# A change to a kernel

A Trainium2 kernel in raw Bass. Each change is traced through the code before it is run; then its result is given, and at the end why.

## The inputs

From the reference program:

~~~python
kernel_name = 'mk_gnn_resnorm_d4_gnn_r32_4e3367'
~~~

The reference program's inputs, by name, type and shape:

~~~text
x: float32 [3125, 128]
src: int32 [103125]
dst: int32 [103125]
edge_attr_32: float32 [103125, 32]
edge_type_50: int32 [103125]
L0_gnn_W: float32 [128, 128]
L0_gnn_att_src: float32 [4, 32]
L0_gnn_att_dst: float32 [4, 32]
L0_gnn_bias: float32 [128]
L0_gnn_bn_gamma: float32 [128]
L0_gnn_bn_beta: float32 [128]
L0_gnn_ln_gamma: float32 [128]
L0_gnn_ln_beta: float32 [128]
L0_gnn_res_W: float32 [128, 128]
L0_gnn_res_b: float32 [128]
L0_gnn_bnres_gamma: float32 [128]
L0_gnn_bnres_beta: float32 [128]
L1_gnn_W: float32 [128, 128]
L1_gnn_b: float32 [128]
L1_gnn_gamma: float32 [128]
L1_gnn_beta: float32 [128]
L2_gnn_bases: float32 [4, 128, 128]
L2_gnn_comps: float32 [50, 4]
L2_gnn_alpha: float32 [50, 1]
L3_gnn_W1: float32 [160, 256]
L3_gnn_b1: float32 [256]
L3_gnn_g1: float32 [256]
L3_gnn_be1: float32 [256]
L3_gnn_W2: float32 [256, 128]
L3_gnn_b2: float32 [128]
L3_gnn_Wu: float32 [256, 128]
L3_gnn_bu: float32 [128]
L3_gnn_gu: float32 [128]
L3_gnn_beu: float32 [128]
~~~

## The kernel

This version passes the check below. Parts that the changes do not touch are left out, as marked.

~~~python
from contextlib import ExitStack
import concourse.bass as bass
from concourse import mybir
F32 = mybir.dt.float32
BF16 = mybir.dt.bfloat16
F16 = mybir.dt.float16
I32 = mybir.dt.int32
ALU = mybir.AluOpType
ACT = mybir.ActivationFunctionType
AX_X = mybir.AxisListType.X
ENG = mybir.EngineType
P = 128
N, E, D = 3125, 103125, 128
HEADS, HC = 4, 32
EDIM, HID = 32, 256
REL, BASES = 50, 4
NT = -(-N // P)
LAST = N - (NT - 1) * P
NPAD = NT * P
PAD_NODE = NPAD - 1
ET = -(-E // P)
SLOTS = ET + NT - 1
SG = -(-SLOTS // P)
SPAD = SG * P
RING = 10
HALF = RING // 2
ITER = SLOTS // RING
assert ITER * RING == SLOTS
RING3 = 3 * RING
# ... lines 30 to 38 stand in the diff
ACC_ROWS = NPAD + P
BIG = 1e30
EPS = 1e-5
STAGES = ["slots_made", "base_max", "att_made", "rows_made", "base_scale", "a_zeros", "edge_values",
# ... lines 43 to 45 left out
STAGE = {name: n + 1 for n, name in enumerate(STAGES)}
VECS = ["att_src", "att_dst", "bias", "bn_g", "bn_b", "ln_g", "ln_b", "res_b", "bnres_g", "bnres_b",
        "b_l1", "g_l1", "be_l1", "bu", "gu", "beu"]
def gnn_stack(nc, x, src_t, dst_t, typ_t, attr_t, W0, resW, vec, W1T, bases, comps, alpha, W1x, W1e, b1, g1, be1,
              W2, b2, Wu, out):
    with ExitStack() as ctx:
        def sb(name, shape, dt=F32):
            return ctx.enter_context(nc.sbuf_tensor(name, shape, dt))
        def sem(name):
            return ctx.enter_context(nc.semaphore(name))
        events = {}
        def ev(name):
            if name not in events:
# ... lines 59 to 65 stand in the diff
        X = sb("X", [P, NT, D])
        H = sb("H", [P, NT, D])
        ACCB = sb("ACCB", [P, NT * COLS3])
# ... lines 69 to 75 stand in the diff
        ARENA = sb("ARENA", [P, SPAD * 21])
        def carve(buf, at, *dims):
            n = 1
            for d in dims:
                n *= d
            names = "abcd"[:len(dims)]
            return buf[:, at:at + n].rearrange("p (" + " ".join(names) + ") -> p " + " ".join(names),
                                               **dict(zip(names[1:], dims[1:])))
        AS = carve(ARENA, 0, SPAD, 4)
        ADAS = carve(ARENA, SPAD * 4, SPAD, 8)
        EXF = carve(ARENA, SPAD * 12, SPAD, 9)
# ... lines 87 to 97 stand in the diff
        FIRSTC = T12[:, SPAD * 4:SPAD * 5]
# ... lines 99 to 115 stand in the diff
        MSG2 = carve(ACCB, MS * P, 2, MS, P)
        SRCH = ARENA[:, l2r + 8 * P:l2r + 8 * P + SPAD // 2].bitcast(F16)
# ... lines 118 to 120 left out
        HC3 = carve(ARENA, l3r, RING3, HID)
        ZB = carve(ARENA, l3r + RING3 * HID, MS, HID)
# ... lines 123 to 132 stand in the diff
        iotab = sb("iotab", [P, P], BF16)
        pcol = sb("pcol", [P, 1])
        trashcol = sb("trashcol", [P, 2])
        ident = sb("ident", [P, P])
        identb = sb("identb", [P, P], BF16)
        identh = sb("identh", [P, P], F16)
        tri = sb("tri", [P, P])
        ones = sb("ones", [P, P])
# ... lines 141 to 151 left out
        coefb = sb("coefb", [REL, 3, BASES], BF16)
# ... lines 153 to 155 left out
        W2T = carve(ARENA, SPAD * 20, 2, D)
# ... lines 157 to 163 stand in the diff
        jcol = sb("jcol", [P, SG])
        slots = sb("slots", [P, 3, SG])
# ... lines 166 to 172 left out
        istage = sb("istage", [P, 2, HALF], I32)
        GR = sb("GR", [P, RING, D])
        A3 = GR[:, :, :]
        OH = sb("OH", [P, MS, P])
# ... lines 177 to 179 left out
        WIDE = ctx.enter_context(nc.psum_tensor("WIDE", [P, 7 * 512], F32))
        LASTB = ctx.enter_context(nc.psum_tensor("LASTB", [P, 512], F32))
# ... lines 182 to 187 stand in the diff
            return v.unsqueeze(1).broadcast_to([P, NT, v.shape[-1]])
        def over_features(v, n=D):
            return v.unsqueeze(2).broadcast_to([P, v.shape[1], n])
        landed = [sem(f"gather_landed{q}") for q in range(RING)]
        attr_landed = [sem(f"attr_landed{q}") for q in range(RING)]
        weights_loaded = sem("weights_loaded")
        stage_done = sem("stage_done")
# ... lines 195 to 215 left out
        def fills3(i, q):
            return i * (RING3 // RING) + (q // RING + 1)
        def tile_registers(engine, i, ahead=0, step=RING):
            return nc.values_load_multi_w_load_instructions(
                ttab[0:1, 1, bass.ds(i * step + ahead, RING)], engines=[engine], min_val=0, max_val=NT - 1,
                skip_runtime_bounds_check_because="the slot table is clamped to the node tiles when it is made")[1]
        @block.sync
        def _(sp):
            def store_nodes(table, tile):
                return sp.dma_start(table.rearrange("(t p) f -> p t f", p=P), tile)
# ... lines 226 to 241 left out
            sp.wait_ge(stage_done, STAGE["slots_made"])
            for k in range(2):
                sp.dma_start(slot_dram[k].rearrange("(g p) a -> p (g a)", p=P), sloti[:, k, :]).then_inc(ev("slots_stored"), 16)
            sp.wait_ge(ev("slots_stored"), 32)
# ... lines 246 to 259 stand in the diff
            for k, dst in enumerate([T1, T2, ACC1, ACC1B, H[:, :, :]]):
                sp.dma_start(dst, acc_dram[k][0:NPAD, :].rearrange("(t p) f -> p t f", p=P)).then_inc(ev("acc_loaded"), 16)
            sp.wait_ge(stage_done, STAGE["p_made"])
            store_nodes(p_dram, PN).then_inc(ev("p_stored"), 16)
            sp.wait_ge(stage_done, STAGE["l3_ready"])
            with sp.Fori(0, ITER) as i:
                tiles = nc.values_load_multi_w_load_instructions(
# ... lines 267 to 277 left out
        def _(pool):
# ... lines 279 to 287 left out
            for k, table in enumerate((dst_t, src_t, typ_t)):
                for g in range(SG):
                    pool.indirect_dma_start(RI[:, k, g, :], None, table[:, :],
                                            bass.IndirectOffsetOnAxis(ap=sloti[:, 0, g:g + 1], axis=0)
# ... lines 292 to 326 stand in the diff
            with pool.Fori(0, ITER) as i:
                for h in range(2):
                    for q in range(h * HALF, (h + 1) * HALF):
                        pool.wait_ge(landed[q], i * 16 + base)
# ... lines 331 to 340 left out
            for q in range(RING):
                pool.wait_ge(landed[q], base + ITER * 16)
            pool.sem_inc(ev("scatters_done"), 1)
            pool.wait_ge(stage_done, STAGE["x3_made"])
            clear_sums()
# ... lines 346 to 352 stand in the diff
                h, k = divmod(c, HALF)
                if k == 0:
                    for b in range(c, c + HALF):
                        pool.wait_ge(landed[b], (fills3(i, q) - 1) * 16 + base)
# ... lines 357 to 365 left out
        def _(pe):
# ... lines 367 to 392 left out
            for n, (arr, b) in enumerate([(DL, 2), (SR, 4), (TR, 0), (HI, 2), (LO, 4)]):
# ... lines 394 to 396 left out
                for g in range(SG):
                    last = pe.transpose(WIDE[:, b * 512 + g * P:b * 512 + (g + 1) * P], arr[:, g, :], ident[:, :])
                last.then_inc(ev("column_turned"), 1)
# ... lines 400 to 434 stand in the diff
                    pe.wait_ge(ev("as_row_copied"), hd - 1)
                for g in range(SG):
# ... lines 437 to 455 left out
            for n in range(HEADS + 1):
                if n >= 2:
                    pe.wait_ge(ev("max_copied"), n - 1)
                for g in range(SG):
# ... lines 460 to 474 stand in the diff
            pe.wait_ge(ev("l0_xt2_copied"), 1)
            project(ACC1, resWs[:, :]).then_inc(ev("l0_res"), 1)
            node_sums(H, 3)
            node_sums(H, 4)
            pe.wait_ge(stage_done, STAGE["x1_made"])
            transpose_nodes(X).then_inc(ev("l1_xt"), 1)
# ... lines 481 to 518 stand in the diff
            transpose_nodes(T1).then_inc(ev("l2_xt"), 1)
# ... lines 520 to 543 left out
            ts = tile_registers(ENG.PE, 0)
# ... lines 545 to 608 left out
        def _(act):
            link = Chain(act, act_step)
            devs = [0]
            def copy(dst, src):
                return act.activation(dst, src, ACT.Copy)
            def deviation(n):
                devs[0] += 1
                act.wait_ge(var_ready, devs[0])
# ... lines 617 to 637 stand in the diff
            act.activation(EXF[:, :, 0:HEADS], ADAS[:, :, 0:HEADS], ACT.Exp).then_inc(ev("ex"), 1)
            act.wait_ge(stage_done, STAGE["loop_argument"])
            act.activation(SMN[:, 1, :, :], SMN[:, 0, :, :], ACT.Exp).then_inc(ev("loop_ex"), 1)
# ... lines 641 to 648 left out
            copy(T1, NODES).then_inc(ev("l1_xt_copied"), 1)
            act.sem_inc(ev("l1_coefs_copied"), 1)
            with act.Fori(0, ITER) as i:
                for h in range(2):
# ... lines 653 to 663 stand in the diff
            act.wait_ge(ev("l2_xt"), 1)
            copy(T2, NODES).then_inc(ev("l2_xt_copied"), 1)
# ... lines 666 to 689 left out
            with act.Fori(0, ITER) as i:
                for q in range(RING):
# ... lines 692 to 698 stand in the diff
            act.wait_ge(ev("l3_xt"), 1)
            copy(T1, NODES).then_inc(ev("l3_xt_copied"), 1)
            act.wait_ge(ev("w2_turned"), 1)
            copy(W2T.rearrange("p k f -> p (k f)"), WIDE[:, 0:2 * P]).then_inc(ev("w2t_copied"), 1)
# ... lines 703 to 708 left out
            def copy_edge_part(i, q):
                j = i * RING3 + q
                act.wait_ge(ev("l3_edge_part"), j + 1 + RING)
                act.wait_ge(ev("l3_scaled"), j + 1)
# ... lines 713 to 719 stand in the diff
            def gelu_step(i, q):
# ... lines 721 to 742 left out
        def _(v):
# ... lines 744 to 749 left out
            def tt(out, a, b, op):
                return v.tensor_tensor(out, a, b, op)
            def ts1(out, a, s, op, s2=None, op2=None):
                if op2 is None:
                    return v.tensor_scalar(out, a, s, None, op)
                return v.tensor_scalar(out, a, s, s2, op, op2)
# ... lines 756 to 838 left out
            link(v.scalar_tensor_tensor(out=LO, in0=HI, scalar=-float(P), in1=SR, op0=ALU.mult, op1=ALU.add))
            for g in range(SG):
# ... lines 841 to 848 stand in the diff
            link(ts1(wsum[0:1, 1:2], wsum[0:1, 1:2], 2.0 ** -100, ALU.max))
# ... lines 850 to 856 left out
            link(ts1(coef[:, 0:BASES], coef[:, 0:BASES], wsum[0:REL, 2:3], ALU.mult))
            for part in range(3):
# ... lines 859 to 890 stand in the diff
            link(ts1(AT, FIRST.unsqueeze(2).broadcast_to([P, SG, HEADS, P]), BIG, ALU.mult, -BIG, ALU.add))
# ... lines 892 to 940 left out
            for n in range(HEADS + 1):
                v.wait_ge(ev("max_turned"), n + 1)
                b = (n % 2) * 1024
                dst = MT[:, :, n] if n < HEADS else FIRSTC
# ... lines 945 to 956 left out
            def add_sums(name, acc, q, j, t, credit, banks=tuple(range(MS))):
                v.wait_ge(ev(name + "_sums"), j + 1 + credit)
# ... lines 959 to 988 stand in the diff
            link(tt(SMN[:, 3, :, :], ADN[:, :, 4:8], ADN[:, :, 0:4], ALU.add))
            link(leaky(SMN[:, 3, :, :], SMN[:, 3, :, :]))
# ... lines 991 to 1002 stand in the diff
            layer_norm(T1, T1)
            affine(T1, V("ln_g"), V("ln_b"))
            v.wait_ge(ev("l0_res"), 1)
# ... lines 1006 to 1018 left out
            v.wait_ge(ev("l1_h"), 1)
# ... lines 1020 to 1069 stand in the diff
            affine(T1, V("g_l1"), V("be_l1"))
            link(v.scalar_tensor_tensor(out=X[:, :, :], in0=X[:, :, :], scalar=2.0, in1=T1, op0=ALU.mult, op1=ALU.add))
# ... lines 1072 to 1125 left out
            for t in range(NT):
                v.wait_ge(ev("l3_p"), t + 1)
                tt(PN[:, t, :], bank(t % 4, HID), B1[:, :], ALU.add).then_inc(ev("l3_p_copied"), 1)
            v.wait_ge(ev("l3_p_copied"), NT)
# ... lines 1130 to 1136 stand in the diff
            made("l3_ready")
            def inverse(i, q, n):
                at = q % RING3
# ... lines 1140 to 1177 left out
            def add_step(i, q):
                if q % RING == 0:
                    tiles[:] = tile_registers(ENG.DVE, i, q, RING3)
                if exists(i, q + 2):
# ... lines 1182 to 1187 stand in the diff
                norm(0, q)
            steps3(v, add_step)
            v.wait_ge(ev("l3_sums_added"), SLOTS + MS)
# ... lines 1191 to 1212 left out
        return nc.dram_tensor(name, a.shape, mybir.dt.from_np(a.dtype), kind="ExternalInput").ap()
# ... lines 1214 to 1248 left out
~~~

## The check

Each version is built for the chip and then run in the instruction-level simulator with its race detector on. The run must end, and the outputs must be finite and agree with the reference within bounds. A version can fail by a data race, a semaphore race, a deadlock, NaN or inf, wrong values, a read of memory that it has not written, or a refusal by the build. The simulator fills memory that was never written with NaN and refuses most reads of bytes that still belong to an earlier tile.

## Change 1, to the kernel above

~~~diff
--- before.py
+++ after.py
@@ -30,9 +30,7 @@
 ITER3 = SLOTS // RING3 - 1
 EDGE_AHEAD, COPY_AHEAD, SQUARES_AHEAD = 23, 22, 16
 INV_STEPS, INV_FROM = 12, 5
-L1_BANKS = (0, 1, 5, 6, 7)
 MS = 5
-COLS0 = D + 2 * HEADS + 1
 COLS3 = HID + 1
 NACC = 5
 TRASH = NPAD
@@ -59,7 +57,7 @@
                 events[name] = sem(name)
             return events[name]
         h_dram = nc.dram_tensor("h_dram", (NPAD, D), F32, kind="Internal").ap()
-        as_dram = nc.dram_tensor("as_dram", (NPAD, HEADS), F32, kind="Internal").ap()
+        rows_dram = [nc.dram_tensor(f"rows_dram{k}", (SPAD * P,), F16 if k == 2 else BF16, kind="Internal").ap() for k in range(3)]
         p_dram = nc.dram_tensor("p_dram", (NPAD, HID), F32, kind="Internal").ap()
         slot_dram = [nc.dram_tensor(f"slot_dram{k}", (SPAD, 1), I32, kind="Internal").ap() for k in range(2)]
         acc_dram = [nc.dram_tensor(f"acc_dram{k}", (ACC_ROWS, D), F32, kind="Internal").ap() for k in range(NACC)]
@@ -69,7 +67,6 @@
         T12 = sb("T12", [P, SPAD * 8])
         T1 = T12[:, 0:NT * D].rearrange("p (t f) -> p t f", f=D)
         T2 = T12[:, NT * D:2 * NT * D].rearrange("p (t f) -> p t f", f=D)
-        ACC0 = ACCB[:, 0:NT * COLS0].rearrange("p (t f) -> p t f", f=COLS0)
         ACC1 = ACCB[:, 0:NT * D].rearrange("p (t f) -> p t f", f=D)
         ACC1B = ACCB[:, NT * D:2 * NT * D].rearrange("p (t f) -> p t f", f=D)
         ACC3 = ACCB[:, :].rearrange("p (t f) -> p t f", f=COLS3)
@@ -87,11 +84,16 @@
         DR, SR, TR, DL, HI, LO, VALID, FIRST = [carve(ARENA, SPAD * (12 + k), SG, P) for k in range(8)]
         RI = T12[:, 0:3 * SPAD].bitcast(I32).rearrange("p (k g l) -> p k g l", k=3, l=P)
         HII = T12[:, 3 * SPAD:4 * SPAD].bitcast(I32).rearrange("p (g l) -> p g l", l=P)
-        HIC, LOC = ACCB[:, 0:SPAD], ACCB[:, SPAD:2 * SPAD]
-        OHA = carve(ACCB[:, 2 * SPAD:2 * SPAD + RING * 64].bitcast(BF16), 0, 2, HALF, P)
-        LOA = carve(ACCB[:, 2 * SPAD + RING * 64:2 * SPAD + RING * 128].bitcast(BF16), 0, 2, HALF, P)
-        HIA = carve(ACCB[:, 2 * SPAD + RING * 128:2 * SPAD + RING * 141].bitcast(BF16), 0, 2, HALF, 26)
-        OTA = carve(ACCB, 2 * SPAD + RING * 141, 2, HALF, P)
+        ROWB = carve(T12[:, SPAD * 5:SPAD * 6].bitcast(BF16), 0, 2, SG, P)
+        ROWH = carve(T12[:, SPAD * 6:SPAD * 6 + SPAD // 2].bitcast(F16), 0, SG, P)
+        spread = ACCB[:, 0:6 * HALF * P].bitcast(BF16)
+        BCAST = carve(spread, 0, 2, 2, HALF * P)
+        OTLO = carve(spread, 4 * HALF * P, 2, HALF, P)
+        OTDST = carve(spread, 6 * HALF * P, 2, HALF, P)
+        HIA = carve(spread, 8 * HALF * P, 2, HALF, NT)
+        PICK = carve(ACCB, 6 * HALF * P, HALF, NT, HEADS)
+        LOA0 = carve(T12[:, 0:HALF * P].bitcast(BF16), 0, 2, HALF, P)
+        HIA0 = carve(T12[:, HALF * P:HALF * P + HALF * NT + 3].bitcast(BF16), 0, 2, HALF, NT)
         VT, AT = carve(T12, 0, SG, HEADS, P), carve(T12, SPAD * 4, SG, HEADS, P)
         FT = carve(ACCB, 0, SG, HEADS, P)
         MT = carve(ACCB, 0, SPAD, HEADS)
@@ -99,17 +101,18 @@
         R_FM, R_LM, R_FD, R_LD, R_LINK, R_W = [ARENA[0:HEADS, SPAD * (12 + k):SPAD * (13 + k)] for k in (1, 2, 3, 4, 5, 8)]
         R_CF, R_CB, R_A = [ACCB[0:HEADS, SPAD * (4 + k):SPAD * (5 + k)] for k in range(3)]
         R_OUT = R_LD
-        MSG0 = carve(ARENA, 0, MS, COLS0)
         COEF = carve(ARENA, 0, SPAD, BASES)
         YP = [carve(ARENA[:, o:o + NT * 2 * D].bitcast(F16), 0, NT, BASES * D)
               for o in (SPAD * 4, SPAD * 4 + NT * 2 * D)]
         l1r = SPAD * 4
         OHT = carve(ARENA[:, l1r:l1r + RING * 64].bitcast(BF16), 0, 2, HALF, P)
         OTT = carve(ARENA[:, l1r + RING * 64:l1r + RING * 128].bitcast(BF16), 0, 2, HALF, P)
+        SRCROWS = carve(ARENA[:, l1r + RING * 128:l1r + RING * 192].bitcast(F16), 0, 2, HALF * P)
         JUNK = carve(ARENA, l1r + RING * 192, 2, P)
         DUP = carve(ARENA, SPAD * 8, SPAD)
         FIRSTSRC = carve(ARENA, SPAD * 9, SPAD)
         l2r = SPAD * 4 + NT * BASES * D
+        OH01 = carve(ACCB, 0, RING, P)
         OH2 = carve(ACCB[:, 3 * MS * P:3 * MS * P + MS * P // 2].bitcast(F16), 0, MS, P)
         OT2 = carve(ACCB[:, 4 * MS * P:5 * MS * P].bitcast(F16), 0, MS, 2, P)
         EQ = carve(ACCB, 0, MS, P)
@@ -123,10 +126,12 @@
         SQ = carve(ARENA, l3r + (RING3 + MS) * HID, 2, HID)
         GE = carve(ARENA, l3r + (RING3 + MS + 2) * HID, MS, COLS3)
         assert l3r + (RING3 + MS + 2) * HID + MS * COLS3 <= SPAD * 20
-        DLC = sb("DLC", [P, SPAD])
+        DLC = sb("DLC", [P, SPAD], BF16)
+        HIC = sb("HIC", [P, SPAD], BF16)
+        LOC = sb("LOC", [P, SPAD], BF16)
         SRC = sb("SRC", [P, SPAD])
         SRCI = sb("SRCI", [P, SPAD], I32)
-        TYC = sb("TYC", [P, SPAD])
+        TYC = sb("TYC", [P, SPAD], BF16)
         SCI = ARENA[:, SPAD * 20:SPAD * 21].bitcast(I32)
         ttab = sb("ttab", [1, 2, SPAD], I32)
         iota = sb("iota", [P, P])
@@ -157,7 +162,10 @@
         W2U = carve(ARENA, SPAD * 20 + 2 * D, 2, D)
         Wus = sb("Wus", [P, 2, D])
         ADN = sb("ADN", [P, NT, 8])
-        SMN = sb("SMN", [P, 4, NT, 4])
+        ADNB = carve(ACCB[:, 5000:5000 + 12 * NT].bitcast(BF16), 0, 3, NT, 8)
+        zerob = sb("zerob", [P, 512], BF16)
+        SMN = carve(T12, 2 * NT * D, 4, NT, 4)
+        EXT = carve(T12, 2 * NT * D + 16 * NT, NT, 2 * HEADS + 1)
         DIS = sb("DIS", [P, 2, NT])
         HAS = sb("HAS", [P, NT])
         stat = sb("stat", [P, 4, P])
@@ -182,6 +190,7 @@
         def bank(b, n=512):
             return LASTB[:, 0:n] if b == 7 else WIDE[:, b * 512:b * 512 + n]
         NODES = WIDE[:, 0:NT * D].rearrange("p (t f) -> p t f", f=D)
+        EXTP = WIDE[:, NT * D:NT * (D + 2 * HEADS + 1)].rearrange("p (t f) -> p t f", f=2 * HEADS + 1)
         def V(name):
             return VEC[:, VECS.index(name), :]
         def over_tiles(v):
@@ -246,14 +255,31 @@
             for k in range(2):
                 sp.dma_start(ttab[0:1, k, :], slot_dram[k].rearrange("s a -> a s")).then_inc(ev("slots_loaded"), 16)
             sp.wait_ge(stage_done, STAGE["att_made"])
-            store_nodes(as_dram, ADN[:, :, 4:8]).then_inc(ev("as_stored"), 16)
             store_nodes(h_dram, H[:, :, :]).then_inc(ev("h0_stored"), 16)
+            sp.wait_ge(stage_done, STAGE["rows_made"])
+            for k, rows in enumerate((ROWB[:, 0], ROWB[:, 1], ROWH)):
+                sp.dma_start(rows_dram[k].rearrange("(g p l) -> p g l", p=P, l=P), rows).then_inc(ev("rows_stored"), 16)
+            sp.wait_ge(ev("rows_stored"), 48)
+            sp.wait_ge(stage_done, STAGE["a_zeros"])
+            with sp.Fori(0, ITER) as i:
+                for h in range(2):
+                    sp.wait_ge(ev("a_onehot"), i * 2 + h + 1)
+                    for k in range(2):
+                        sp.dma_start(BCAST[:, h, k, :],
+                                     rows_dram[k][bass.ds((i * RING + h * HALF) * P, HALF * P)].partition_broadcast(P)
+                                     ).then_inc(ev(f"a_rows_landed{h}"), 16)
             sp.wait_ge(stage_done, STAGE["h1_made"])
             store_nodes(h_dram, H[:, :, :]).then_inc(ev("h1_stored"), 16)
             sp.wait_ge(ev("zeros_made"), 1)
             for k in range(NACC):
                 sp.dma_start(acc_dram[k].rearrange("(t p) f -> p t f", p=P),
                              carve(T12, 0, NT + 1, D)).then_inc(ev("acc_zero_stored"), 16)
+            sp.wait_ge(stage_done, STAGE["l1_ready"])
+            with sp.Fori(0, ITER) as i:
+                for h in range(2):
+                    sp.wait_ge(ev("l1_repeats"), i * RING + h * HALF + 1)
+                    sp.dma_start(SRCROWS[:, h, :], rows_dram[2][bass.ds((i * RING + h * HALF) * P, HALF * P)].partition_broadcast(P)
+                                 ).then_inc(ev(f"l1_rows_landed{h}"), 16)
             sp.wait_ge(ev("scatters_done"), 1)
             sp.wait_ge(stage_done, STAGE["l2_mixes_done"])
             sp.wait_ge(ev("l2_gathered"), SLOTS + 3 + MS)
@@ -292,35 +318,23 @@
                                             ).then_inc(ev("rows_gathered"), 16)
             def carry_waits():
                 pool.sem_inc(ev("pool_waits_met"), 1)
-            def gather_loop(name, table, ring, free):
-                staged = sem(name + "_indices_staged")
-                with pool.Fori(0, ITER) as i:
-                    for h in range(2):
-                        pool.wait_ge(free, i * RING + (h + 1) * HALF)
-                        pool.tensor_copy(istage[:, h, :], SRCI[:, bass.ds(i * RING + h * HALF, HALF)]).then_inc(staged, 1)
-                        pool.wait_ge(staged, i * 2 + h + 1)
-                        carry_waits()
-                        for k in range(HALF):
-                            q = h * HALF + k
-                            pool.indirect_dma_start(ring[:, q, :], None, table[:, :],
-                                                    bass.IndirectOffsetOnAxis(ap=istage[:, h, k:k + 1], axis=0)
-                                                    ).then_inc(landed[q], 16)
+            def gather_all(table, free):
+                for j in range(SLOTS):
+                    if j >= RING and j % HALF == 0:
+                        pool.wait_ge(free, j // HALF + 1)
+                    pool.indirect_dma_start(GR[:, j % RING, :], None, table[:, :],
+                                            bass.IndirectOffsetOnAxis(ap=SRCI[:, j:j + 1], axis=0)
+                                            ).then_inc(landed[j % RING], 16)
             pool.wait_ge(ev("column_copied"), 5)
-            pool.wait_ge(ev("as_stored"), 16)
-            gather_loop("a", as_dram, GR[:, :, 0:HEADS], ev("a_ring_free"))
             def clear_sums():
                 pool.memset(ACCB[:, :], 0.0).then_inc(ev("sums_cleared"), 1)
-            pool.wait_ge(stage_done, STAGE["ex_argument"])
-            clear_sums()
             pool.wait_ge(ev("h0_stored"), 16)
-            gather_loop("l0", h_dram, GR[:, :, :], ev("l0_messages"))
-            pool.wait_ge(ev("l0_res"), 1)
-            clear_sums()
+            gather_all(h_dram, ev("l0_sums"))
             pool.wait_ge(ev("l1_h"), 1)
             pool.memset(T12[:, 0:(NT + 1) * D], 0.0).then_inc(ev("zeros_made"), 1)
             pool.wait_ge(ev("h1_stored"), 16)
-            gather_loop("l1", h_dram, GR[:, :, :], ev("l1_sums"))
-            base = 3 * ITER * 16
+            gather_all(h_dram, ev("l1_sums"))
+            base = 2 * ITER * 16
             staged = sem("l2_indices_staged")
             pool.wait_ge(ev("acc_zero_stored"), 16 * NACC)
             pool.wait_ge(stage_done, STAGE["scatter_rows_made"])
@@ -346,7 +360,7 @@
             pool.memset(GE, 1.0).then_inc(ev("l3_rings_set"), 1)
             pool.memset(A3, 0.0).then_inc(ev("l3_rings_set"), 1)
             pool.wait_ge(ev("p_stored"), 16)
-            base = 4 * ITER * 16
+            base = 3 * ITER * 16
             staged = sem("l3_indices_staged")
             def gather_step(i, q):
                 c = q % RING
@@ -400,35 +414,23 @@
             pe.wait_ge(stage_done, STAGE["base_scale"])
             pe.matmul(bank(7, 2), ones[0:1, :], wsum[0:1, 2:4], start=True, stop=True).then_inc(ev("base_scale_spread"), 1)
             pe.wait_ge(stage_done, STAGE["a_zeros"])
-            pe.wait_ge(stage_done, STAGE["att_made"])
-            pe.matmul(bank(7, NT), ones[:, :], OTA[:, 0, 0, 0:NT], start=True, stop=False, skip_group_check=True
-                      ).then_inc(ev("deg_cleared"), 1)
-            pe.wait_ge(ev("deg_cleared"), 1)
-            pe.sem_inc(ev("deg_ready"), 1)
             pe.wait_ge(ev("slots_loaded"), 32)
-            pe.sem_inc(ev("a_turned"), 2)
-            pe.sem_inc(ev("a_onehot_read"), 2)
-            pe.sem_inc(ev("a_adas"), 2)
             with pe.Fori(0, ITER) as i:
                 ts = tile_registers(ENG.PE, i)
                 for h in range(2):
                     n = i * 2 + h + 1
-                    pe.wait_ge(ev("a_onehot"), n)
-                    pe.wait_ge(ev("a_turned_copied"), n)
-                    for k in range(HALF):
-                        last = pe.transpose(bank(h).bitcast(BF16)[:, k * P:(k + 1) * P], OHA[:, h, k, :], identb[:, :])
-                    last.then_inc(ev("a_turned"), 1)
-                    for k in range(HALF):
-                        last = pe.matmul(bank(7, NT), LOA[:, h, k, :], HIA[:, h, k, 0:NT], start=False, stop=False,
-                                         skip_group_check=True)
-                    last.then_inc(ev("a_onehot_read"), 1)
-                    pe.wait_ge(ev("a_turned_copied"), n + 2)
+                    pe.wait_ge(ev("a_onehot"), n + 2)
+                    pe.wait_ge(ev("a_picked"), n)
                     pe.wait_ge(ev("a_adas_copied"), n)
                     for k in range(HALF):
-                        last = pe.matmul(bank(2 + h)[:, k * 8:(k + 1) * 8], OTA[:, h, k, :],
-                                         ADN[:, bass.ds(ts[h * HALF + k], 1), :].rearrange("p a b -> p (a b)"),
-                                         start=True, stop=True)
-                    last.then_inc(ev("a_adas"), 1)
+                        for part in range(3):
+                            pe.matmul(bank(h)[:, k * NT * HEADS:(k + 1) * NT * HEADS], OTLO[:, h, k, :],
+                                      ADNB[:, part, :, HEADS:2 * HEADS], start=(part == 0), stop=(part == 2))
+                        for part in range(3):
+                            last = pe.matmul(bank(2 + h)[:, k * 8:(k + 1) * 8], OTDST[:, h, k, :],
+                                             ADNB[:, part, bass.ds(ts[h * HALF + k], 1), :].rearrange("p a b -> p (a b)"),
+                                             start=(part == 0), stop=(part == 2))
+                    last.then_inc(ev("a_values"), 1)
             pe.wait_ge(stage_done, STAGE["edge_values"])
             for hd in range(HEADS):
                 if hd >= 2:
@@ -460,15 +462,31 @@
                     in_ = VT[:, g, n, :] if n < HEADS else FIRST[:, g, :]
                     last = pe.transpose(WIDE[:, (n % 2) * 1024 + g * P:(n % 2) * 1024 + (g + 1) * P], in_, ident[:, :])
                 last.then_inc(ev("max_turned"), 1)
+            def clear_nodes():
+                for b in range(7):
+                    last = pe.matmul(bank(b), identb[:, :], zerob[:, :], start=True, stop=False, skip_group_check=True)
+                return last
             pe.wait_ge(ev("max_copied"), HEADS + 1)
-            pe.sem_inc(ev("l0_sums"), RING)
+            clear_nodes().then_inc(ev("l0_cleared"), 1)
+            pe.matmul(bank(7, NT), identb[:, :], zerob[:, 0:NT], start=True, stop=False, skip_group_check=True
+                      ).then_inc(ev("l0_cleared"), 1)
+            pe.wait_ge(ev("l0_cleared"), 2)
+            pe.sem_inc(ev("l0_sums"), 2)
             with pe.Fori(0, ITER) as i:
-                for q in range(RING):
-                    j = i * RING + q
-                    pe.wait_ge(ev("l0_sums_added"), j + 1)
-                    pe.wait_ge(ev("l0_messages"), j + 1 + RING)
-                    pe.matmul(bank(q % MS, COLS0), OH[:, q % MS, :], MSG0[:, q % MS, :], start=True, stop=True
-                              ).then_inc(ev("l0_sums"), 1)
+                ts = tile_registers(ENG.PE, i)
+                for h in range(2):
+                    pe.wait_ge(ev("l0_messages"), i * 2 + h + 1)
+                    for k in range(HALF):
+                        q = h * HALF + k
+                        t = bass.ds(ts[q], 1)
+                        pe.matmul(NODES[:, t, :].rearrange("p a b -> p (a b)"), OH01[:, q, :], GR[:, q, :],
+                                  start=False, stop=False, skip_group_check=True)
+                        pe.matmul(EXTP[:, t, :].rearrange("p a b -> p (a b)"), OH01[:, q, :],
+                                  EXF[:, bass.ds(i * RING + q, 1), :].rearrange("p a b -> p (a b)"),
+                                  start=False, stop=False, skip_group_check=True)
+                        last = pe.matmul(bank(7, NT), LOA0[:, h, k, :], HIA0[:, h, k, :], start=False, stop=False,
+                                         skip_group_check=True)
+                    last.then_inc(ev("l0_sums"), 1)
             node_sums(T1, 1)
             transpose_nodes(X).then_inc(ev("l0_xt2"), 1)
             node_sums(T1, 2)
@@ -481,38 +499,36 @@
             pe.wait_ge(ev("l1_xt_copied"), 1)
             project(T1, W1Ts[:, :]).then_inc(ev("l1_h"), 1)
             pe.wait_ge(stage_done, STAGE["l1_ready"])
-            pe.sem_inc(ev("l1_sums"), RING)
+            clear_nodes().then_inc(ev("l1_cleared"), 1)
+            pe.wait_ge(ev("l1_cleared"), 1)
+            pe.sem_inc(ev("l1_sums"), 2)
             pe.sem_inc(ev("l1_types_turned"), 2)
             pe.sem_inc(ev("l1_coefs"), 2)
-            def sources(j, r):
-                pe.wait_ge(ev("l1_repeats"), j + 1)
-                pe.matmul(bank(2 + r, P), SRCH[:, bass.ds(j, 1)].broadcast_to([P, P]), identh[:, :], start=True, stop=True
-                          ).then_inc(ev("l1_sources"), 1)
-            sources(0, 0)
             with pe.Fori(0, ITER) as i:
+                ts = tile_registers(ENG.PE, i)
                 for h in range(2):
                     n = i * 2 + h + 1
+                    pe.wait_ge(ev("l1_onehot"), n)
                     for k in range(HALF):
                         q = h * HALF + k
-                        j = i * RING + q
-                        sources(j + 1, (q + 1) % 2)
-                        pe.wait_ge(ev("l1_sums_added"), j + 1)
-                        pe.wait_ge(ev("l1_onehot"), j + 1)
-                        pe.wait_ge(landed[q], i * 16 + (2 * ITER * 16 + 16))
-                        pe.matmul(bank(L1_BANKS[q % MS], D), OH[:, q % MS, :], GR[:, q, :], start=True, stop=True
-                                  ).then_inc(ev("l1_sums"), 1)
+                        pe.wait_ge(landed[q], i * 16 + (ITER * 16 + 16))
+                        summed = pe.matmul(NODES[:, bass.ds(ts[q], 1), :].rearrange("p a b -> p (a b)"), OH01[:, q, :], GR[:, q, :],
+                                           start=False, stop=False, skip_group_check=True)
+                        if k == HALF - 1:
+                            summed.then_inc(ev("l1_sums"), 1)
                         if k == 0:
                             pe.wait_ge(ev("l1_type_onehot"), n)
                             pe.wait_ge(ev("l1_coefs_copied"), n)
                             for kk in range(HALF):
-                                last = pe.transpose(bank(4).bitcast(BF16)[:, kk * P:(kk + 1) * P], OHT[:, h, kk, :], identb[:, :])
+                                last = pe.transpose(LASTB[:, 0:HALF * P // 2].bitcast(BF16)[:, kk * P:(kk + 1) * P],
+                                                    OHT[:, h, kk, :], identb[:, :])
                             last.then_inc(ev("l1_types_turned"), 1)
                         if k == 2:
                             pe.wait_ge(ev("l1_types_copied"), n)
                         for kk in ((), (), (0, 1), (2, 3), (4,))[k]:
-                            c = 3 * P + kk * BASES
+                            c = HALF * P // 2 + kk * BASES
                             for part in range(3):
-                                last = pe.matmul(bank(4)[:, c:c + BASES], OTT[0:REL, h, kk, :], coefb[:, part, :],
+                                last = pe.matmul(LASTB[:, c:c + BASES], OTT[0:REL, h, kk, :], coefb[:, part, :],
                                                  start=(part == 0), stop=(part == 2))
                     last.then_inc(ev("l1_coefs"), 1)
             pe.wait_ge(stage_done, STAGE["l2_scaled"])
@@ -617,21 +633,15 @@
                 act.activation(stat[:, 2, 0:n], stat[:, 1, 0:n], ACT.Sqrt).then_inc(dev_ready, 1)
             act.wait_ge(ev("l0_xt"), 1)
             copy(ACC1B, NODES).then_inc(ev("l0_xt_copied"), 1)
-            for n, (dst, b) in enumerate([(DLC[:, :], 2), (SRC[:, :], 4), (TYC[:, :], 0), (HIC, 2), (LOC, 4)]):
+            for n, (dst, b) in enumerate([(DLC[:, :], 2), (SRC[:, :], 4), (TYC[:, :], 0), (HIC[:, :], 2), (LOC[:, :], 4)]):
                 act.wait_ge(ev("column_turned"), n + 1)
                 if n == 1:
                     link(copy(SRCI[:, :], WIDE[:, b * 512:b * 512 + SPAD]))
                 copy(dst, WIDE[:, b * 512:b * 512 + SPAD]).then_inc(ev("column_copied"), 1)
-            act.wait_ge(ev("deg_ready"), 1)
-            act.sem_inc(ev("a_turned_copied"), 2)
             act.sem_inc(ev("a_adas_copied"), 2)
             with act.Fori(0, ITER) as i:
                 for h in range(2):
-                    act.wait_ge(ev("a_turned"), i * 2 + h + 3)
-                    act.wait_ge(ev("a_adas"), i * 2 + h + 1)
-                    copy(OTA[:, h, :, :].rearrange("p k e -> p (k e)"), bank(h).bitcast(BF16)[:, 0:HALF * P]
-                         ).then_inc(ev("a_turned_copied"), 1)
-                    act.wait_ge(ev("a_adas"), i * 2 + h + 3)
+                    act.wait_ge(ev("a_values"), i * 2 + h + 1)
                     copy(ADAS[:, bass.ds(i * RING + h * HALF, HALF), :],
                          bank(2 + h)[:, 0:HALF * 8].rearrange("p (k c) -> p k c", c=8)).then_inc(ev("a_adas_copied"), 1)
             act.wait_ge(stage_done, STAGE["ex_argument"])
@@ -653,11 +663,11 @@
                     n = i * 2 + h + 1
                     act.wait_ge(ev("l1_types_turned"), n + 2)
                     act.wait_ge(ev("l1_coefs"), n)
-                    copy(OTT[:, h, :, :].rearrange("p k e -> p (k e)"), bank(4).bitcast(BF16)[:, 0:HALF * P]
+                    copy(OTT[:, h, :, :].rearrange("p k e -> p (k e)"), LASTB[:, 0:HALF * P // 2].bitcast(BF16)
                          ).then_inc(ev("l1_types_copied"), 1)
                     act.wait_ge(ev("l1_coefs"), n + 2)
                     copy(COEF[:, bass.ds(i * RING + h * HALF, HALF), :],
-                         bank(4)[:, 3 * P:3 * P + HALF * BASES].rearrange("p (k b) -> p k b", b=BASES)
+                         LASTB[:, HALF * P // 2:HALF * P // 2 + HALF * BASES].rearrange("p (k b) -> p k b", b=BASES)
                          ).then_inc(ev("l1_coefs_copied"), 1)
             deviation(NT)
             deviation(NT)
@@ -692,7 +702,7 @@
                     j = i * RING + q
                     mix_first(j + 2, q + 2)
                     act.wait_ge(ev("l2_summed"), j + 1 + MS)
-                    act.wait_ge(landed[q], i * 16 + 3 * ITER * 16)
+                    act.wait_ge(landed[q], i * 16 + 2 * ITER * 16)
                     copy(GR[:, q, :], bank(5 + q % 2, D)).then_inc(ev("l2_sum_copied"), 1)
                     copy_turned(j + 4, q + 4)
             deviation(NT)
@@ -713,7 +723,7 @@
                 copy(HC3[:, q % RING3, :], bank(5 + q % 2, HID)).then_inc(ev("l3_edge_copied"), 1)
             def squares(i, q):
                 c = q % RING3
-                act.wait_ge(landed[q % RING], fills3(i, q) * 16 + 4 * ITER * 16)
+                act.wait_ge(landed[q % RING], fills3(i, q) * 16 + 3 * ITER * 16)
                 act.wait_ge(ev("l3_squares"), i * RING3 + q + 1)
                 act.activation(SQ[:, q % 2, :], HC3[:, c, :], ACT.Square, accum_out=SS[:, 0, c:c + 1]
                                ).then_inc(ev("l3_squares"), 1)
@@ -841,8 +851,11 @@
                 link(ts1(DL[:, g, :], DR[:, g, :], slots[:, 2, g:g + 1], ALU.add))
             link(ts1(VALID, DL, 0.0, ALU.is_ge))
             link(v.scalar_tensor_tensor(out=VALID, in0=DL, scalar=float(P), in1=VALID, op0=ALU.is_lt, op1=ALU.mult))
-            link(v.scalar_tensor_tensor(out=HI, in0=HI, scalar=-float(P), in1=VALID, op0=ALU.add, op1=ALU.mult))
-            link(ts1(HI, HI, float(P), ALU.add))
+            link(v.tensor_copy(ROWB[:, 0], DL))
+            link(v.tensor_copy(ROWB[:, 1], LO))
+            link(ts1(ROWH, SR, -float(NPAD // 2), ALU.add))
+            link(v.scalar_tensor_tensor(out=LO, in0=LO, scalar=-float(P), in1=VALID, op0=ALU.add, op1=ALU.mult))
+            link(ts1(LO, LO, float(P), ALU.add))
             made("rows_made")
             v.wait_ge(ev("base_max_turned"), 1)
             link(v.tensor_reduce(wsum[0:1, 1:2], bank(7, P)[0:1, :], AX_X, ALU.max))
@@ -859,32 +872,46 @@
                 link(v.tensor_copy(coefb[:, part, :], coef[:, 0:BASES]))
                 if part < 2:
                     link(tt(coef[:, 0:BASES], coef[:, 0:BASES], coefb[:, part, :], ALU.subtract))
-            link(v.memset(OTA[:, 0, 0, :], 0.0))
+            link(v.memset(zerob[:, :], 0.0))
+            for part in range(3):
+                link(v.tensor_copy(ADNB[:, part], ADN[:, :, :] if part == 0 else EXT[:, :, 0:8]))
+                if part < 2:
+                    link(tt(EXT[:, :, 0:8], ADN[:, :, :] if part == 0 else EXT[:, :, 0:8], ADNB[:, part], ALU.subtract))
             link(v.memset(AS[:, SLOTS:SPAD, :], 0.0))
             link(v.memset(ADAS[:, SLOTS:SPAD, :], 0.0))
             made("a_zeros")
             v.wait_ge(ev("column_copied"), 5)
             link(ts1(SRC[:, :], SRC[:, :], -float(NPAD // 2), ALU.add))
-            v.sem_inc(ev("a_ring_free"), RING)
-            with v.Fori(0, ITER) as i:
-                for h in range(2):
-                    n = i * 2 + h + 1
-                    at = i * RING + h * HALF
-                    v.wait_ge(ev("a_onehot_read"), n)
-                    v.wait_ge(ev("a_turned"), n)
-                    for k in range(HALF):
-                        j = at + k
-                        ts1(OHA[:, h, k, :], iotab[:, :], DLC[:, bass.ds(j, 1)], ALU.is_equal)
-                        ts1(LOA[:, h, k, :], iotab[:, :], LOC[:, bass.ds(j, 1)], ALU.is_equal)
-                        last = ts1(HIA[:, h, k, 0:NT], iotab[:, 0:NT], HIC[:, bass.ds(j, 1)], ALU.is_equal)
-                    last.then_inc(ev("a_onehot"), 1)
-                    for q in range(h * HALF, (h + 1) * HALF):
-                        v.wait_ge(landed[q], i * 16 + 16)
-                    v.tensor_copy(AS[:, bass.ds(at, HALF), :], GR[:, h * HALF:(h + 1) * HALF, 0:HEADS]).then_inc(ev("a_ring_free"), HALF)
-            v.wait_ge(ev("a_ring_free"), SLOTS + RING)
+            v.sem_inc(ev("a_onehot"), 2)
+            v.sem_inc(ev("a_picked"), 2)
+            def a_onehot(i, h):
+                n = i * 2 + h + 1
+                v.wait_ge(ev(f"a_rows_landed{h}"), i * 32 + 32)
+                v.wait_ge(ev("a_picked"), n)
+                ts1(OTDST[:, h, :, :].rearrange("p k e -> p (k e)"), BCAST[:, h, 0, :], pcol[:, 0:1], ALU.is_equal)
+                ts1(OTLO[:, h, :, :].rearrange("p k e -> p (k e)"), BCAST[:, h, 1, :], pcol[:, 0:1], ALU.is_equal)
+                tt(HIA[:, h, :, :], iotab[:, 0:NT].unsqueeze(1).broadcast_to([P, HALF, NT]),
+                   HIC[:, bass.ds(i * RING + h * HALF, HALF)].unsqueeze(2).broadcast_to([P, HALF, NT]),
+                   ALU.is_equal).then_inc(ev("a_onehot"), 1)
+            def a_pick(i, h):
+                v.wait_ge(ev("a_values"), i * 2 + h + 1)
+                tt(PICK, bank(h)[:, 0:HALF * NT * HEADS].rearrange("p (k t c) -> p k t c", k=HALF, c=HEADS),
+                   HIA[:, h, :, :].unsqueeze(3).broadcast_to([P, HALF, NT, HEADS]), ALU.mult).then_inc(ev("a_masked"), 1)
+                v.wait_ge(ev("a_masked"), i * 2 + h + 1)
+                v.tensor_reduce(AS[:, bass.ds(i * RING + h * HALF, HALF), :], PICK.rearrange("p k t c -> p k c t"),
+                                AX_X, ALU.add).then_inc(ev("a_picked"), 1)
+            a_onehot(0, 0)
+            with v.Fori(0, ITER - 1) as i:
+                a_onehot(i, 1)
+                a_pick(i, 0)
+                a_onehot(i + 1, 0)
+                a_pick(i, 1)
+            a_onehot(ITER - 1, 1)
+            a_pick(ITER - 1, 0)
+            v.wait_ge(ev("a_picked"), 2 * ITER + 1)
+            a_pick(ITER - 1, 1)
+            v.wait_ge(ev("a_picked"), 2 * ITER + 2)
             v.wait_ge(ev("a_adas_copied"), 2 * ITER + 2)
-            v.wait_ge(ev("a_onehot_read"), 2 * ITER + 2)
-            link(v.tensor_copy(DIS[:, 1, :], bank(7, NT)))
             made("edge_values")
             link(tt(FIRST[:, :, 1:P], DR[:, :, 1:P], DR[:, :, 0:P - 1], ALU.is_equal))
             link(v.memset(FIRST[:, :, 0:1], 0.0))
@@ -959,30 +986,30 @@
                 v.wait_ge(ev(name + "_sums_added"), j + MS)
                 a = acc[:, bass.ds(t, 1), :].rearrange("p a b -> p (a b)")
                 tt(a, a, bank(banks[q % MS], acc.shape[-1]), ALU.add).then_inc(ev(name + "_sums_added"), 1)
-            v.wait_ge(ev("sums_cleared"), 1)
-            v.wait_ge(ev("slots_loaded"), 32)
-            v.sem_inc(ev("l0_sums_added"), MS)
-            v.sem_inc(ev("l0_messages"), RING)
             with v.Fori(0, ITER) as i:
-                tiles = tile_registers(ENG.DVE, i)
-                for q in range(RING + 1):
-                    if q < RING:
-                        j = i * RING + q
-                        r = q % MS
-                        v.wait_ge(ev("l0_sums"), j + 1 + RING - MS)
-                        ts1(OH[:, r, :], iota[:, :], DLC[:, bass.ds(j, 1)], ALU.is_equal)
-                        v.tensor_copy(MSG0[:, r, D:COLS0], EXF[:, bass.ds(j, 1), :].rearrange("p a b -> p (a b)")
-                                      )
-                        v.wait_ge(landed[q], i * 16 + (ITER * 16 + 16))
-                        tt(MSG0[:, r, 0:D].rearrange("p (h c) -> p h c", h=HEADS), GR[:, q, :].rearrange("p (h c) -> p h c", h=HEADS),
-                           EXF[:, bass.ds(j, 1), 0:HEADS].rearrange("p a b -> p (a b)").unsqueeze(2).broadcast_to([P, HEADS, HC]),
-                           ALU.mult).then_inc(ev("l0_messages"), 1)
-                    if q >= 1:
-                        add_sums("l0", ACC0, q - 1, i * RING + q - 1, tiles[q - 1], RING)
-            v.wait_ge(ev("l0_sums_added"), SLOTS + MS)
+                for h in range(2):
+                    at = i * RING + h * HALF
+                    ring = slice(h * HALF, (h + 1) * HALF)
+                    column = [P, HALF, P]
+                    v.wait_ge(ev("l0_sums"), i * 2 + h + 1)
+                    tt(OH01[:, ring, :], iota[:, :].unsqueeze(1).broadcast_to(column),
+                       DLC[:, bass.ds(at, HALF)].unsqueeze(2).broadcast_to(column), ALU.is_equal)
+                    tt(LOA0[:, h, :, :], iotab[:, :].unsqueeze(1).broadcast_to(column),
+                       LOC[:, bass.ds(at, HALF)].unsqueeze(2).broadcast_to(column), ALU.is_equal)
+                    tt(HIA0[:, h, :, :], iotab[:, 0:NT].unsqueeze(1).broadcast_to([P, HALF, NT]),
+                       HIC[:, bass.ds(at, HALF)].unsqueeze(2).broadcast_to([P, HALF, NT]), ALU.is_equal)
+                    for q in range(h * HALF, (h + 1) * HALF):
+                        v.wait_ge(landed[q], i * 16 + 16)
+                    messages = GR[:, ring, :].rearrange("p k (h c) -> p k h c", h=HEADS)
+                    tt(messages, messages,
+                       EXF[:, bass.ds(at, HALF), 0:HEADS].unsqueeze(3).broadcast_to([P, HALF, HEADS, HC]),
+                       ALU.mult).then_inc(ev("l0_messages"), 1)
+            v.wait_ge(ev("l0_sums"), 2 * ITER + 2)
+            link(v.tensor_copy(DIS[:, 1, :], bank(7, NT)))
+            link(v.tensor_copy(EXT[:, :, :], EXTP))
             EXL = SMN[:, 1, :, :]
-            link(ts1(HAS[:, :], ACC0[:, :, COLS0 - 1], BIG, ALU.mult, -BIG, ALU.add))
-            link(tt(SMN[:, 2, :, :], ACC0[:, :, D + 4:D + 8], HAS[:, :].unsqueeze(2).broadcast_to([P, NT, HEADS]), ALU.add))
+            link(ts1(HAS[:, :], EXT[:, :, 2 * HEADS], BIG, ALU.mult, -BIG, ALU.add))
+            link(tt(SMN[:, 2, :, :], EXT[:, :, HEADS:2 * HEADS], HAS[:, :].unsqueeze(2).broadcast_to([P, NT, HEADS]), ALU.add))
             link(tt(SMN[:, 2, :, :], SMN[:, 2, :, :], ADN[:, :, 4:8], ALU.max))
             link(tt(SMN[:, 2, :, :], SMN[:, 2, :, :], ADN[:, :, 0:4], ALU.add))
             link(leaky(SMN[:, 2, :, :], SMN[:, 2, :, :]))
@@ -991,12 +1018,12 @@
             link(tt(SMN[:, 0, :, :], SMN[:, 3, :, :], SMN[:, 2, :, :], ALU.subtract))
             made("loop_argument")
             v.wait_ge(ev("loop_ex"), 1)
-            link(tt(SMN[:, 2, :, :], ACC0[:, :, D:D + 4], EXL, ALU.add))
+            link(tt(SMN[:, 2, :, :], EXT[:, :, 0:HEADS], EXL, ALU.add))
             link(v.reciprocal(SMN[:, 3, :, :], SMN[:, 2, :, :]))
             by_head = [P, NT, HEADS, HC]
             T1H, HH = T1.rearrange("p t (h c) -> p t h c", h=HEADS), H[:, :, :].rearrange("p t (h c) -> p t h c", h=HEADS)
             link(tt(T1H, HH, EXL.unsqueeze(3).broadcast_to(by_head), ALU.mult))
-            link(tt(T1, T1, ACC0[:, :, 0:D], ALU.add))
+            link(tt(T1, T1, NODES, ALU.add))
             link(tt(T1H, T1H, SMN[:, 3, :, :].unsqueeze(3).broadcast_to(by_head), ALU.mult))
             link(tt(T1, T1, over_tiles(V("bias")), ALU.add))
             batch_norm(T1, T2, V("bn_g"), V("bn_b"))
@@ -1020,50 +1047,47 @@
             link(tt(H[:, :, :], NODES, over_tiles(V("b_l1")), ALU.add))
             link(tt(H[:, :, :], H[:, :, :], over_features(DIS[:, 0, :]), ALU.mult))
             made("h1_made")
-            v.wait_ge(ev("sums_cleared"), 2)
             link(v.tensor_copy(SRCH, SRC[:, :]))
             link(v.memset(OHT, 0.0))
             link(v.memset(DUP, 0.0))
-            v.sem_inc(ev("l1_sums_added"), MS)
-            v.sem_inc(ev("l1_repeats"), 2)
+            v.sem_inc(ev("l1_repeats"), 2 * HALF)
             made("l1_ready")
             def l1_types(at, h, n):
                 v.wait_ge(ev("l1_types_turned"), n)
                 for k in range(HALF):
                     last = ts1(OHT[:, h, k, 0:REL], iotab[:, 0:REL], TYC[:, bass.ds(at + k, 1)], ALU.is_equal)
                 last.then_inc(ev("l1_type_onehot"), 1)
-            def l1_onehot(j, q):
-                v.wait_ge(ev("l1_sums"), j + 1 + RING - MS)
-                ts1(OH[:, q % MS, :], iota[:, :], DLC[:, bass.ds(j, 1)], ALU.is_equal).then_inc(ev("l1_onehot"), 1)
+            def l1_onehot(i, h):
+                v.wait_ge(ev("l1_sums"), i * 2 + h + 1)
+                tt(OH01[:, h * HALF:(h + 1) * HALF, :], iota[:, :].unsqueeze(1).broadcast_to([P, HALF, P]),
+                   DLC[:, bass.ds(i * RING + h * HALF, HALF)].unsqueeze(2).broadcast_to([P, HALF, P]),
+                   ALU.is_equal).then_inc(ev("l1_onehot"), 1)
             l1_types(0, 0, 1)
-            l1_onehot(0, 0)
             with v.Fori(0, ITER) as i:
-                tiles = tile_registers(ENG.DVE, i)
                 for q in range(RING):
                     j = i * RING + q
-                    l1_onehot(j + 1, q + 1)
-                    v.wait_ge(ev("l1_sources"), j + 1)
-                    v.wait_ge(ev("l1_repeats"), j + 1)
-                    v.scalar_tensor_tensor(out=JUNK[:, q % 2, :], in0=bank(2 + q % 2, P),
+                    if q % HALF == 0:
+                        l1_onehot(i, q // HALF)
+                    if q % HALF == 0:
+                        v.wait_ge(ev(f"l1_rows_landed{q // HALF}"), i * 16 + 16)
+                    v.wait_ge(ev("l1_repeats"), j + 2 * HALF - 1)
+                    v.scalar_tensor_tensor(out=JUNK[:, q % 2, :], in0=SRCROWS[:, q // HALF, q % HALF * P:(q % HALF + 1) * P],
                                            scalar=SRC[:, bass.ds(j, 1)], in1=tri[:, :], op0=ALU.is_equal,
                                            op1=ALU.mult, accum_out=DUP[:, bass.ds(j, 1)]).then_inc(ev("l1_repeats"), 1)
                     if q % HALF == 1:
                         h = 1 - q // HALF
                         l1_types(i * RING + (q // HALF + 1) * HALF, h, i * 2 + q // HALF + 2)
-                    if q >= 1:
-                        add_sums("l1", ACC1, q - 1, j - 1, tiles[q - 1], RING, L1_BANKS)
-                add_sums("l1", ACC1, RING - 1, i * RING + RING - 1, tiles[RING - 1], RING, L1_BANKS)
-            v.wait_ge(ev("l1_repeats"), SLOTS + 2)
+            v.wait_ge(ev("l1_repeats"), SLOTS + 2 * HALF)
             link(ts1(FIRSTSRC, DUP, 0.5, ALU.is_lt))
             link(v.scalar_tensor_tensor(out=FIRSTSRC, in0=SRC[:, :], scalar=trashcol[:, 1:2], in1=FIRSTSRC,
                                         op0=ALU.subtract, op1=ALU.mult))
             link(ts1(SCI, FIRSTSRC, trashcol[:, 0:1], ALU.add))
             v.wait_ge(ev("l1_coefs_copied"), 2 * ITER + 1)
             made("scatter_rows_made")
-            v.wait_ge(ev("l1_sums_added"), SLOTS + MS)
+            v.wait_ge(ev("l1_sums"), 2 * ITER + 2)
             v.wait_ge(ev("h1_stored"), 16)
             v.wait_ge(ev("acc_zero_stored"), 16 * NACC)
-            link(tt(T1, ACC1, H[:, :, :], ALU.add))
+            link(tt(T1, NODES, H[:, :, :], ALU.add))
             link(tt(T1, T1, over_features(DIS[:, 0, :]), ALU.mult))
             link(ts1(T1, T1, 0.0, ALU.max))
             layer_norm(T1, T1)
@@ -1130,7 +1154,7 @@
             made("p_made")
             v.wait_ge(ev("l3_xu"), 1)
             link(tt(H[:, :, :], NODES, over_tiles(V("bu")), ALU.add))
-            v.wait_ge(ev("sums_cleared"), 3)
+            v.wait_ge(ev("sums_cleared"), 1)
             v.wait_ge(ev("l3_rings_set"), 2)
             v.sem_inc(ev("l3_sums_added"), MS)
             v.sem_inc(ev("l3_scaled"), RING3)
@@ -1182,6 +1206,7 @@
                     norm(i, q + 2)
                 add_sums("l3", ACC3, q, i * RING3 + q, tiles[q % RING], MS)
             tiles = []
+            v.wait_ge(ev("slots_loaded"), 32)
             for n in range(INV_STEPS):
                 inverse(0, 0, n)
             for q in range(2):
~~~

### Trace

1. Inventory, in diff order.
 - Constants: L1_BANKS and COLS0 go.
 - DRAM: `as_dram` becomes `rows_dram[0..2]`.
 - ACCB, T12 and ARENA are recarved: ROWB, ROWH, BCAST, OTLO, OTDST, HIA, PICK, LOA0, HIA0, SRCROWS, OH01, ADNB, SMN, EXT.
 - DLC, HIC, LOC and TYC become BF16 tensors; `zerob` is new; EXTP is a PSUM view.
 - SP: row stores, a BCAST loop and an SRCROWS loop.
 - Pool: unrolled `gather_all`, two `clear_sums` removed, bases 4 and 3 become 3 and 2.
 - PE: attention loop, layer-0 and layer-1 sums accumulated in NODES, types moved to LASTB.
 - ACT: fewer copies, new landed bases.
 - DVE: row masks, bf16 split, pick loop, layer-0 and layer-1 loops, `l1_repeats` seeded with 10, `sums_cleared` 1, `slots_loaded` wait moved.

2. Sizes. NT=25, SLOTS=830, SPAD=896, ITER=83. `spread` holds 7680 bf16 and HIA ends at 5120+250=5370. PICK is ACCB 3840..4340; ADNB is 5000..5300 and holds 600 bf16 = 3·25·8. SMN is T12 6400..6800 and EXT 6800..7025, below 7168. ROWB/ROWH end at 5824. SRCROWS is ARENA 4864..5504 and JUNK starts at 5504. All fit, without mutual overlap inside a phase.

3. Does AT (T12 3584..7168) overwrite ROWB before its store finishes? SP does `wait_ge(ev("rows_stored"), 48)` before any BCAST load, and DVE waits on `a_rows_landed`, so every AT write follows. Closed.

4. Attention loop, BCAST ring. SP waits `a_onehot >= i*2+h+1`, seeded 2. Trip (1,0) needs 3, reached when `a_onehot(0,0)` finishes its three operations on the in-order DVE queue, which are all the readers of BCAST[0]. That half is released as a whole. Landed counts are 32 per trip per h, and the next pair is issued only after the previous 32 were consumed. Closed.

5. Attention loop, PE and picks. PE at n needs `a_onehot >= n+2`, `a_picked >= n` and `a_adas_copied >= n`. Trip (1,0), n=3, needs a_picked 3 = seed 2 plus pick(0,0), so bank 0 is free. DVE reads bank h while PE writes the other of 0/1, and ACT reads 2+h under `a_values`. The tail: waits of 167 and 168 match 2+165 and 2+166. PICK has one buffer, but the `a_picked` wait in the onehot between two picks covers the prior reduce. Bank columns reach 500 of 512, and each three-part group closes before the next `start`, as the Trainium skill's PSUM page requires of groups sharing a bank. Closed.

6. Is a bf16 `DLC[:, j]` legal as a per-partition scalar? The Trainium skill's VectorE page says a [P,1] operand may be any 1-, 2- or 4-byte dtype and is converted on load. Integers outside 0..127 never round into that range in bf16, so equality stays exact. LO is copied to ROWB before it is masked to 128, so the source rows stay whole and the degree one-hot drops invalid edges. Uses in left-out lines are not judged.

7. Layer 0. `clear_nodes` writes zeros over banks 0..6 with start and bank 7 gets 25 columns, so later start=False matmuls add onto zeros. NODES tiles are 128-aligned, and EXTP is columns 3200..3425, inside bank 6. DVE waits `l0_sums >= i*2+h+1`, seeded 2; PE waits `l0_messages`. The gather at j=10 waits 3 (half 0 summed), and j=825 waits 166 = 2+164 halves, covering slots 815..819. DVE reads NODES, EXTP and bank 7 only after 168. Closed. The wait on `ex` before EXF is read lies in left-out lines.

8. Landed bases. Two gather passes give 2·83·16 before layer 2, and the scatters bring it to 3·83·16; the printed waits follow. `sums_cleared` now has one increment and a wait of 1. Closed.

9. Layer 1, PSUM. Types and coefficients share LASTB: transposes in 0..320, coefficients 320..340. PE's transposes wait `l1_coefs_copied >= n` and its coefficient matmuls wait `l1_types_copied >= n`, while sums go to banks 0..6. No collision there.

10. Layer 1, SRCROWS. SP: `sp.wait_ge(ev("l1_repeats"), i * RING + h * HALF + 1)`, then a DMA overwrites the whole of `SRCROWS[:, h, :]`, five slots of 128. DVE: `v.sem_inc(ev("l1_repeats"), 2 * HALF)`, then each slot's `scalar_tensor_tensor` reads `SRCROWS[:, q // HALF, q % HALF * P:...]` and adds 1. Is a half empty when SP refills it?

11. Trips by hand. (0,0) needs 1 and (0,1) needs 6; the seed 10 passes both, into unused halves. (1,0) needs 11: seed 10 plus one finished slot, j=0. The half being refilled also holds j=1..4, whose reads finish only at 15. (1,1) needs 16 = j=0..5, while j=6..9 still read half 1. Middle trip (40,0) needs 401 = 391 finished slots (j=0..390); slots 391..394 remain unread in that half. Last trip (82,1) needs 826 = j up to 815, with 816..819 open. Every refill is four slots short.

12. Does anything else order them? SP has no other wait in that loop. DVE's `l1_repeats >= j+9` only follows its own earlier slots, and `l1_rows_landed{h}` is checked only at q%HALF==0, so at j=1..4 nothing holds DVE against the second load. For half 0, `l1_rows_landed0 >= 16` was already met by the first load. The DMA write into columns 128..640 of half 0 is therefore unordered with DVE's reads of j=1..4. The contrast with step 4 is the release point: there it came after the last reader, here after the first.

13. Weighing. Nothing printed before layer 1 fails. The unordered pair of step 12 exists on every schedule from SP's third load on, in SBUF, between a DMA write and VectorE reads. Wrong duplicate flags are possible only if the DMA lands early, so the race is met first. The forecast is a data race on SRCROWS.

Verdict before the run: it fails with a data race (chance of passing: 4 in 100).

### Result

The version failed with a data race.

~~~text
RaceCondition: Single-core race (core 0)
WRITE(ARENA) without proper synchronization with prior op READ(ARENA) which is DVE instruction #1891, but this WRITE is only synchronized with DVE instructions through #1890. The current op is SDMA packets on HWDGE queue of SP (qSPDynamicHW) engines 0,1,2,3,4,5,6,7,8,9,10,11,12,13,14,15 (#381 on engine 0).
Prior Instruction I-11344 : DVE TensorScalarPtr out=[dt.float32@ARENA_set+5632:[[18816, 128], [1, 128]], dt.float32@ARENA_set:R[DVE_tmp_11342][[18816, 128], [1, 1]]] in=[dt.float16@ARENA_set+9856:[[37632, 128], [1, 128]], dt.float32@SRC_set:R[DVE_tmp_11349][[896, 128], [1, 1]], dt.float32@tri_set:[[128, 128], [1, 128]]] op0=AluOpType.is_equal reverse0=False op1=AluOpType.mult reverse1=False apply_transpose=False is_tensor_scalar_addr=False is_scalar_tensor_tensor=True is_tensor_tensor_scan=False negate_second_output=False  update:S[l1_repeats]++1
Current Instruction I-154 :  SP DMACopy out=[dt.float16@ARENA_set+9728:[[37632, 128], [1, 640]], R64[SP_bcreg0_lo:SP_bcreg0_hi]] in=[dt.float16@rows_dram2_set:R[SP_tmp_152][[0, 128], [1, 640]], R64[SP_bcreg0_lo:SP_bcreg0_hi]] queue=qSPDynamicHW mode=Copy oob_is_err=True cce_op=AluOpType.bypass single_packet=False ant_dge_precooked=True  update:S[l1_rows_landed0]+=16
~~~

## Trying a fix

Steps 10 to 12 found it. The read at 9856 lies 128 past the write's start 9728, so it is slot j=1 of half 0; synchronization through #1890 covers only j=0. A refill must wait for all five readers, a count of `i * RING + h * HALF + HALF`.

~~~diff
--- before.py
+++ after.py
@@ -278,5 +278,5 @@
             with sp.Fori(0, ITER) as i:
                 for h in range(2):
-                    sp.wait_ge(ev("l1_repeats"), i * RING + h * HALF + 1)
+                    sp.wait_ge(ev("l1_repeats"), i * RING + h * HALF + HALF)
                     sp.dma_start(SRCROWS[:, h, :], rows_dram[2][bass.ds((i * RING + h * HALF) * P, HALF * P)].partition_broadcast(P)
                                  ).then_inc(ev(f"l1_rows_landed{h}"), 16)
~~~

Trips (0,0) and (0,1) need 5 and 10, both met by the seed 10. Trip (1,0) needs 15, hence j=0..4 read; trip (82,1) needs 830, below the final 840. DVE reaches each count before it waits for that refill, so no cycle forms. Each refill's landing increments also follow DVE's previous landed wait. The remaining risk is a fault in layer 1's tail or later that the race hid, partly in left-out lines. Chance of passing: 88 in 100.

The patched version passed the check.

The run confirms that the larger count orders the reported pair, and it shows no further fault in the simulator; the patched version was not run on a chip. The patch cures the fault: each refill now follows the fifth read of its half. It gives up only the overlap of that refill with the four remaining reads. A refill of one half can still overlap reads of the other, and no part of the change is lost.

## Why change 1 failed

The rule, from the code and the message, is that a DMA refill must wait for another engine's last read of what it overwrites. Before the change, one count freed what one matmul filled. `sources(j, r)` waited for `l1_repeats` of j + 1 against a seed of 2, so slot j - 2, the last user of its bank, had been read. The change made the fill five slots long and left the wait in single slots.

On a chip the engines meet only through semaphores, as the Trainium skill's architecture page states, so an early DMA could spoil the duplicate flags. How often it lands early was not run.

The trace in hindsight. Steps 10 to 12 decided it, and the counts of step 11 hold when recounted.

Step 4 has one false phrase: "its three operations on the in-order DVE queue, which are all the readers of BCAST[0]". Two of the three read BCAST; the HIA comparison reads `iotab` and `HIC`. The release in step 4 still stands.

Step 7 left the `ex` wait to unprinted lines. The patched version, which differs from the failing one only in the SP wait, passed the check, so that doubt and the closed checks of steps 2 to 9 raised no complaint in the simulator.

To carry over. When per-slot production is replaced by one write, by a DMA or an engine, that fills several slots, check that the refill's wait count, less the semaphore's seed, reaches the last reader of the whole block rather than the first.
